# Two attention layers followed by a top-2 mixture of experts

A Trainium2 kernel in Tile, and a series of changes to it. Each change is traced through the code, then its result is given.

The first part handles 512-row segments: layer norm, block-local and dilated attention, gating, and the projections and router logits for the second part, with intermediates kept in DRAM tiles such as `x1_d`, `xn_d` and `qk_d`. After routing, each of four batches gets a pass for score maxima and a pass of causal attention, with queries and keys each split into a rounded part and a residual held in `qk_d`. Python generators for the next batch's projection, the experts and the output stage are wrapped in `Side` objects, and `along` steps them between the pieces of attention, so their instructions interleave in the code's order on the PE, Vector, Scalar and Pool engines. `Places` loads keys and queries into a limited set of tiles as those come free, and `made_qk` records which segments are stored. Data order follows from tracked tile accesses, which become semaphore waits, and slot order follows from each tag's first writes.

## The inputs

The reference program's inputs, by name, type and shape:

~~~text
L0_attn_x: float32 [4, 2048, 256]
L0_attn_Wqkv: float32 [768, 256]
L0_attn_Wout: float32 [256, 256]
L0_ffn_weight_fp8: float32 [256, 256]
L0_ffn_bias: float32 [256]
L0_ffn_input_scale: float32 [1]
L0_ffn_weight_scale: float32 [1]
L1_attn_wq: float32 [256, 256]
L1_attn_bq: float32 [256]
L1_attn_wk: float32 [256, 256]
L1_attn_bk: float32 [256]
L1_attn_wv: float32 [256, 256]
L1_attn_bv: float32 [256]
L1_attn_wo: float32 [256, 256]
L1_attn_bo: float32 [256]
L1_ffn_wg: float32 [256, 8]
L1_ffn_w1: float32 [8, 256, 1024]
L1_ffn_b1: float32 [8, 1024]
L1_ffn_w2: float32 [8, 1024, 256]
L1_ffn_b2: float32 [8, 256]
~~~

## The kernel

This version passes the check below. Parts that the changes do not touch are left out, as marked.

~~~python
from contextlib import ExitStack
import numpy as np
import concourse.bass as bass
import concourse.tile as tile
from concourse import mybir
from concourse._compat import with_exitstack
from concourse.masks import make_identity
F32 = mybir.dt.float32
I32 = mybir.dt.int32
BF16 = mybir.dt.bfloat16
F32R = mybir.dt.float32r
AF = mybir.ActivationFunctionType
ALU = mybir.AluOpType
AX = mybir.AxisListType
PSUM = bass.MemoryType.PSUM
DRAM = bass.MemoryType.DRAM
P = 128
B, M, D = 4, 2048, 256
H, HD = 16, 16
NT = B * M // P
TPB = M // P
SEG, DIL = 512, 8
NSEG = B * M // SEG
SPT = SEG // P
KN = SEG // DIL
BLK = 64
E, HID = 8, 1024
CAP = 2 * (B * M // E)
NSLOT = E * CAP
LN_EPS = 1e-5
FP8_MAX = 448.0
SCALE = HD ** -0.5
NEG = -1e30
def bc(ap, shape):
    return ap.to_broadcast(list(shape))
@with_exitstack
def d2_kernel(ctx: ExitStack, tc: tile.TileContext, t: dict):
# ... lines 38 to 40 left out
    const = ctx.enter_context(tc.tile_pool(name="const", bufs=1))
    dram = ctx.enter_context(tc.tile_pool(name="dram", bufs=1, space=DRAM))
    first = ExitStack()
    ps_sc = first.enter_context(tc.tile_pool(name="ps_sc", bufs=2, space=PSUM))
    ps_mm = first.enter_context(tc.tile_pool(name="ps_mm", bufs=4, space=PSUM))
    def sc_tile():
        return ps_sc.tile([P, 2, 512], F32, tag="sc", name="sc")
    def mm_tile():
        return ps_mm.tile([P, 512], F32, tag="mm", name="mm")
    eout = dram.tile([NSLOT, D], F32, tag="eout", name="eout")
    x1_d = dram.tile([B * M, D], F32, tag="x1_d", name="x1_d")
    xn_d = dram.tile([B * M + 1, D], F32, tag="xn_d", name="xn_d")
    yT_d = dram.tile([NSEG, P, 2, SEG], F32, tag="yT_d", name="yT_d")
    VW = H * (HD + 1) + 15
    xT_d = dram.tile([NSEG, P, 2, SEG], F32, tag="xT_d", name="xT_d")
    qk_d = dram.tile([NSEG, 2, 2, HD, H, SEG], F32, tag="qk_d", name="qk_d")
    nm_d = dram.tile([NSEG, 4, 2, 4 * SEG], F32, tag="nm_d", name="nm_d")
    zm_d = dram.tile([2, 4 * SEG], F32, tag="zm_d", name="zm_d")
    va_d = dram.tile([NSEG, P, SPT, VW], F32, tag="va_d", name="va_d")
    den_d = dram.tile([NSEG, H, SEG], F32, tag="den_d", name="den_d")
    rec_d = dram.tile([NSEG, H, SEG], F32, tag="rec_d", name="rec_d")
# ... lines 62 to 64 left out
    }
    def rows(d, n):
        return d[n * SEG : (n + 1) * SEG, :].rearrange("(a p) d -> p a d", p=P)
    ident = const.tile([P, P], F32, tag="ident", name="ident")
    make_identity(nc, ident)
    nhalf = const.tile([P, NT], F32, tag="nhalf", name="nhalf")
    nc.gpsimd.memset(nhalf, -0.5)
    minus = const.tile([P, SPT], F32, tag="minus", name="minus")
    nc.gpsimd.memset(minus, -1.0)
    gates = const.tile([P, 2, NT], F32, tag="gates", name="gates")
    slot_g = const.tile([P, 2, NT], I32, tag="slot_g", name="slot_g")
    source = const.tile([P, NSLOT // P], I32, tag="source", name="source")
    wqk = const.tile([P, 2, 2 * D], F32, tag="wqk", name="wqk")
    bqk = const.tile([P, 4], F32, tag="bqk", name="bqk")
    pp = ctx.enter_context(tc.tile_pool(name="pp", bufs=2))
    logits = const.tile([P, NT, E], F32, tag="logits", name="logits")
    oh = const.tile([P, 2, NT, E], BF16, tag="oh", name="oh")
    kmax = const.tile([P, 2, NT], F32, tag="kmax", name="kmax")
    erev = const.tile([P, 1, E], F32, tag="erev", name="erev")
# ... lines 84 to 87 left out
    def choose(pool, tiles):
        n = tiles.stop - tiles.start
        FULL = [P, n, E]
        sm = pool.tile(FULL, F32, tag="sm", name="sm")
        key = pool.tile(FULL, F32, tag="key", name="key")
        red = pool.tile([P, n], F32, tag="red", name="red")
        lg = logits[:, tiles, :]
        nc.vector.tensor_reduce(red, lg, AX.X, ALU.max)
        nc.vector.tensor_tensor(sm, lg, bc(red[:, :, None], FULL), ALU.subtract)
        nc.scalar.activation(sm, sm, AF.Exp)
        yield
        nc.vector.tensor_reduce(red, sm, AX.X, ALU.add)
        nc.vector.reciprocal(red, red)
        yield
        nc.vector.tensor_tensor(sm, sm, bc(red[:, :, None], FULL), ALU.mult)
        for k in range(2):
            top, km, hot = gates[:, k, tiles], kmax[:, k, tiles], oh[:, k, tiles, :]
            nc.vector.tensor_reduce(top, sm, AX.X, ALU.max)
            yield
            nc.vector.tensor_tensor(key, sm, bc(top[:, :, None], FULL), ALU.is_equal)
            nc.vector.tensor_tensor(key, key, bc(erev, FULL), ALU.mult)
            yield
            nc.vector.tensor_reduce(km, key, AX.X, ALU.max)
            nc.vector.tensor_tensor(hot, key, bc(km[:, :, None], FULL), ALU.is_equal)
            yield
            if k == 0:
                nc.vector.scalar_tensor_tensor(
                    sm.rearrange("p t e -> p (t e)"), hot.rearrange("p t e -> p (t e)"),
                    -2.0, sm.rearrange("p t e -> p (t e)"), ALU.mult, ALU.add,
                )
        nc.vector.tensor_tensor(red, gates[:, 0, tiles], gates[:, 1, tiles], ALU.add)
        nc.vector.reciprocal(red, red)
        nc.vector.tensor_tensor(
            gates[:, :, tiles], gates[:, :, tiles], bc(red[:, None, :], [P, 2, n]), ALU.mult
        )
        yield
    def load_wT(pool, ap, tag, n=D):
        w = pool.tile([P, 2, n], F32, tag=tag, name=tag)
        nc.scalar.dma_start(out=w, in_=ap.rearrange("(c p) n -> p c n", p=P))
        return w
    def load_row(pool, ap, tag, n):
        w = pool.tile([P, n], F32, tag=tag, name=tag)
        nc.scalar.dma_start(out=w, in_=ap.partition_broadcast(P))
        return w
    def ln_stats(small, x, mv, rstd):
        st = small.tile([P, SPT, 6], F32, tag="bn", name="bn")
        for a in range(SPT):
            nc.vector.bn_stats(st[:, a, :], x[:, a, :])
            nc.vector.bn_aggr(mv[:, a, :], st[:, a, :])
        ve = small.tile([P, SPT], F32, tag="ve", name="ve")
        nc.vector.tensor_scalar(ve, mv[:, :, 1], LN_EPS, None, ALU.add)
        nc.gpsimd.tensor_tensor(rstd, ve, nhalf[:, :SPT], ALU.pow)
    def normalize(out, x, mean, rstd):
        nc.vector.tensor_scalar(out, x, mean, rstd, ALU.subtract, ALU.mult)
    def project(b, bank, late=True, sub=nc.vector):
        for i in range(4 * b, 4 * b + 4):
            xT = pp.tile([P, 2, SEG], F32, tag="xT", name="xT", bufs=1)
            nc.sync.dma_start(out=xT, in_=xT_d[i])
            tab = pp.tile([P, 2, SEG], F32, tag="tab", name="tab", bufs=1)
            nc.sync.dma_start(out=tab, in_=t["rope"][i % 4])
            yield 0
            for cc in range(4):
                pq = bank()
                for c in range(2):
                    nc.tensor.matmul(
                        pq, lhsT=wqk[:, c, cc * P : (cc + 1) * P], rhs=xT[:, c, :],
                        start=(c == 0), stop=(c == 1),
                    )
                    if c == 0 and late:
                        yield -0.95
                if not late:
                    yield 1.9
                hl = pp.tile([P, 2, SEG], F32, tag="hl", name="hl")
                ra = hl[:, 1, :]
                rb = pp.tile([P, SEG], F32, tag="rb", name="rb", bufs=1)
                halves = ((slice(0, 64), slice(64, P)), (slice(64, P), slice(0, 64)))
                if late:
                    pb = hl[:, 0, :]
                    nc.vector.tensor_scalar(pb, pq, bqk[:, cc : cc + 1], None, ALU.add)
                    nc.vector.tensor_tensor(ra, pb, tab[:, 0, :], ALU.mult)
                    for lo, hi in halves:
                        nc.vector.tensor_tensor(rb[lo, :], pb[hi, :], tab[hi, 1, :], ALU.mult)
                else:
                    nc.vector.scalar_tensor_tensor(
                        ra, pq, bqk[:, cc : cc + 1], tab[:, 0, :], ALU.add, ALU.mult
                    )
                    for lo, hi in halves:
                        nc.vector.scalar_tensor_tensor(
                            rb[lo, :], pq[hi, :], bqk[hi, cc : cc + 1], tab[hi, 1, :],
                            ALU.add, ALU.mult,
                        )
                (nc.vector if late else nc.gpsimd).tensor_tensor(ra, ra, rb, ALU.add)
                nc.scalar.copy(hl[:, 0, :].bitcast(F32R), ra)
                sub.tensor_tensor(ra, ra, hl[:, 0, :], ALU.subtract)
                to = qk_d[i, cc // 2].rearrange("p (s f) (c h) n -> c s h f p n", s=2, c=2)
                for part in range(2):
                    for half in range(2):
                        nc.sync.dma_start(
                            out=to[cc % 2, half, :, :, part],
                            in_=hl[64 * half : 64 * half + 64, part, :],
                        )
                yield 0.95 if late else 0
    with ExitStack() as l0:
        w0 = l0.enter_context(tc.tile_pool(name="w0", bufs=1))
        p2 = l0.enter_context(tc.tile_pool(name="l0p2", bufs=2))
        small = l0.enter_context(tc.tile_pool(name="l0small", bufs=4))
# ... lines 194 to 197 left out
        w8 = w0.tile([P, 2, D], BF16, tag="w8", name="w8")
        zscale = w0.tile([P, 1], F32, tag="zscale", name="zscale")
# ... lines 200 to 204 left out
        inv_isc = w0.tile([P, 1], F32, tag="inv_isc", name="inv_isc")
        def scale_params():
            nc.vector.tensor_copy(w8, w8f)
            nc.vector.tensor_scalar(zscale, wsc, isc, 0.5, ALU.mult, ALU.mult)
            nc.vector.tensor_scalar(bias, bias, 0.5, None, ALU.mult)
        hmask = w0.tile([P, 2], F32, tag="hmask", name="hmask")
        dmask = w0.tile([P, 2], F32, tag="dmask", name="dmask")
        zero = w0.tile([1, D], F32, tag="zero", name="zero")
        nc.gpsimd.memset(zero, 0.0)
        def load_masks():
            nc.sync.dma_start(out=hmask, in_=t["hmask"])
            nc.sync.dma_start(out=dmask, in_=t["dmask"])
            nc.sync.dma_start(out=xn_d[B * M :, :], in_=zero)
            nc.sync.dma_start(
                out=zm_d.rearrange("p (r n) -> (p r) n", n=D)[None],
                in_=bc(zero[:, None, :], [1, 8 * SEG // D, D]),
            )
        sel = w0.tile([P, 2, 32], F32, tag="sel", name="sel")
        nc.vector.memset(sel, 0.0)
        def select():
            for c in range(2):
                nc.vector.tensor_copy(sel[:, c, 2 * c : 2 * c + 2], dmask)
        vas = []
        for i in range(2):
            v_ = w0.tile([P, SPT, VW], F32, tag=f"vas{i}", name=f"vas{i}")
            nc.gpsimd.memset(v_, 1.0)
            vas.append(v_)
        STEPS = 8
        plan = {}
        def at(step, f, *args):
            plan.setdefault(step, []).append((f, args))
        def segment(g):
            t0 = STEPS * g
            v = {}
            def load():
                v["x"] = x = p2.tile([P, SPT, D], F32, tag="x", name="x", bufs=6)
                nc.sync.dma_start(out=x, in_=rows(x_d, g))
            def stats(key):
                mv = small.tile([P, SPT, 2], F32, tag="mv" + key, name="mv")
                rstd = small.tile([P, SPT], F32, tag="rstd" + key, name="rstd")
                ln_stats(small, v["x"], mv, rstd)
                v["mv"], v["rstd"] = mv, rstd
            def norm_x():
                v["xn"] = xn = p2.tile([P, SPT, D], F32, tag="xn", name="xn", bufs=1)
                for a in range(SPT):
                    normalize(
                        xn[:, a, :], v["x"][:, a, :], v["mv"][:, a, 0:1], v["rstd"][:, a : a + 1]
                    )
            def norm1():
                mr = small.tile([P, SPT], F32, tag="mr", name="mr")
                nc.gpsimd.tensor_tensor(mr, v["mv"][:, :, 0], v["rstd"], ALU.mult)
                nc.gpsimd.tensor_tensor(mr, mr, minus[:, :SPT], ALU.mult)
                v["mr"] = mr
            def norm_x1():
                v["x1n"] = xn = p2.tile([P, SPT, D], F32, tag="x1n", name="x1n", bufs=1)
                for a in range(SPT):
                    nc.scalar.activation(
                        xn[:, a, :], v["x"][:, a, :], AF.Identity,
                        scale=v["rstd"][:, a : a + 1], bias=v["mr"][:, a : a + 1],
                    )
            def turn_x(c):
                if c == 0:
                    v["xnT"] = p2.tile([P, 2, SEG], F32, tag="xnT", name="xnT")
                    v["xdil"] = p2.tile([P, 2, 2, KN], F32, tag="xdil", name="xdil")
                    v["xs"] = p2.tile([P, 2, SEG], F32, tag="xs", name="xs")
# ... lines 270 to 278 left out
            def to_fp8(half):
# ... lines 280 to 283 left out
                mag = p2.tile([P, 2, SEG], F32, tag="mag", name="mag", bufs=1)
# ... lines 285 to 289 left out
                v["xq"] = xq = p2.tile([P, 2, SEG], BF16, tag="xq", name="xq", bufs=5)
                nc.gpsimd.tensor_tensor(xq, xs, mag, ALU.subtract)
            def q_proj(ec):
                if ec == 0:
                    v["qT"] = p2.tile([P, 2, SEG], F32, tag="qT", name="qT")
                pq = mm_tile()
                for c in range(2):
                    nc.tensor.matmul(
                        pq, lhsT=wqkv[:, c, ec * P : (ec + 1) * P], rhs=v["xnT"][:, c, :],
                        start=(c == 0), stop=(c == 1),
                    )
                nc.scalar.mul(v["qT"][:, ec, :], pq, SCALE)
            def kv_proj():
# ... lines 303 to 316 left out
                v["kbd"] = kbd = p2.tile([P, 2, 2, KN], F32, tag="kbd", name="kbd")
                v["vbd"] = vbd = p2.tile([P, 8, 2, HD], F32, tag="vbd", name="vbd", bufs=3)
# ... lines 319 to 328 left out
            def scores0(ec):
                scs = [sc_tile(), sc_tile()]
                for pr in (2, 3, 0, 1):
                    r0 = 32 * pr
                    nc.tensor.matmul(
                        scs[pr // 2][:, pr % 2, :],
                        lhsT=v["kbd"][r0 : r0 + 32, ec, :, :].rearrange("p u k -> p (u k)"),
                        rhs=v["qT"][r0 : r0 + 32, ec, :], start=True, stop=True,
                    )
                v["sc", ec] = scs
            def weigh(i):
                scv = v["sc", i // 2][i % 2].rearrange("p u (n m) -> p (u n) m", m=BLK)
                cm = small.tile([P, 2 * SEG // BLK], F32, tag="cm", name="cm")
                nc.vector.tensor_reduce(cm, scv, AX.X, ALU.max)
                w = p2.tile([P, 2, SEG], F32, tag="w", name="w", bufs=6)
                nc.vector.tensor_tensor(
                    w.rearrange("p u (n m) -> p (u n) m", m=BLK), scv,
                    bc(cm[:, :, None], [P, 2 * SEG // BLK, BLK]), ALU.subtract,
                )
                nc.scalar.activation(w, w, AF.Exp)
                v["w", i] = w
            def values(c):
# ... lines 351 to 358 left out
                if c == 0:
                    v["num"] = p2.tile([P, 2, SEG], F32, tag="num", name="num")
# ... lines 361 to 371 left out
                v["dn"] = dn = p2.tile([P, SEG], F32, tag="dn", name="dn")
                nc.scalar.copy(dn, den)
            def store_sums():
                dn = v["dn"]
                to = den_d[g].rearrange("(c t u) n -> c u t n", c=2, u=2)
                for c in range(2):
                    for u in range(2):
                        nc.sync.dma_start(out=to[c, u], in_=dn[2 * c + u :: 32, :])
            def sums(stage):
                if stage == 0:
                    v["dc"] = small.tile([P, 64], F32, tag="dc", name="dc")
# ... lines 383 to 394 left out
                elif stage == 3:
                    v["rec"] = p2.tile([P, 2, SEG], F32, tag="rec", name="rec", bufs=1)
# ... lines 397 to 401 left out
                else:
                    v["yT"] = p2.tile([P, 2, SEG], F32, tag="yT", name="yT", bufs=1)
                    nc.vector.tensor_tensor(v["yT"], v["num"], v["rec"], ALU.mult)
            def outputs(p):
# ... lines 406 to 414 left out
                v["z", p] = z = p2.tile([P, 2, D], F32, tag="z", name="z")
# ... lines 416 to 419 left out
                v["s", p] = s = p2.tile([P, 2, D], F32, tag="s", name="s")
                nc.scalar.copy(s, po.rearrange("p (u d) -> p u d", u=2))
            def squash(p):
                v["th", p] = th = p2.tile([P, 2, D], F32, tag="th", name="th")
                nc.scalar.activation(th, v["z", p], AF.Tanh)
            def gate(p):
                z, s, x = v["z", p], v["s", p], v["x"][:, 2 * p : 2 * p + 2, :]
                nc.vector.scalar_tensor_tensor(z, v["th", p], 1.0, z, ALU.add, ALU.mult)
                nc.gpsimd.tensor_tensor(s, s, z, ALU.mult)
                nc.gpsimd.tensor_tensor(x, x, s, ALU.add)
            def store():
                nc.sync.dma_start(out=rows(x1_d, g), in_=v["x"])
            def turn_x1(p):
                if p == 0:
                    v["x1nT"] = p2.tile([P, 2, SEG], F32, tag="x1nT", name="x1nT", bufs=1)
# ... lines 435 to 445 left out
            def values1(a):
                pv = mm_tile()
                for c in range(2):
                    nc.tensor.matmul(
                        pv[:, : D + E], lhsT=v["x1nT"][:, c, a * P : (a + 1) * P],
                        rhs=wvg[:, c, :], start=(c == 0), stop=(c == 1),
                    )
                nc.scalar.copy(
                    vas[g % 2][:, a, : H * (HD + 1)].rearrange("p (h d) -> p h d", d=HD + 1)[:, :, 0:HD],
                    pv[:, :D].rearrange("p (h d) -> p h d", d=HD),
                )
                nc.scalar.copy(logits[:, g * SPT + a, :], pv[:, D : D + E])
            def store_x1n():
                nc.sync.dma_start(out=rows(xn_d, g), in_=v["x1n"])
            def store1():
                nc.sync.dma_start(out=xT_d[g], in_=v["x1nT"])
                nc.sync.dma_start(out=va_d[g], in_=vas[g % 2])
# ... lines 463 to 501 left out
        EARLY = 14
# ... lines 503 to 514 left out
    w1p = ctx.enter_context(tc.tile_pool(name="w1p", bufs=1))
    wo = load_wT(w1p, t["woT"], "wo")
    bo = load_row(w1p, t["bo"], "bo", D)
    ROWS = 4 * HD + 2
    ps = [[w1p.tile([P, 4, SEG], F32, tag=f"{s_}{n}", name=f"{s_}{n}") for n in range(m)]
# ... lines 520 to 522 left out
    VG = 4 * (HD + 1) + 15
    ps.append([w1p.tile([P, SPT, VG], F32, tag=f"va{n}", name=f"va{n}") for n in range(6)])
    made_qk, made_nm = set(), set()
    class Places:
        def __init__(self, free, load, there, phases=(0, 1)):
            self.free, self.load, self.there = list(free), load, there
            self.want = [
                (b, ph, g, i) for b in range(B) for ph in phases for g in range(4)
                for i in range(4)
            ]
            self.at = {}
        def fetch(self):
            while self.want and self.free and self.there(*self.want[0]):
                key = self.want.pop(0)
                self.at[key] = self.free.pop(0)
                self.load(self.at[key], *key)
        def done(self, *key):
            self.free.append(self.at.pop(key))
            self.fetch()
    def load_k(kT, b, ph, g, i):
        src = qk_d[4 * b + i, 1].rearrange("p d h n -> (p d) h n")[:, 4 * g : 4 * g + 4, :]
        for u in range(2):
            nc.sync.dma_start(out=kT[32 * u : 32 * u + 32, :, :], in_=src)
    def load_q(qT, b, ph, g, i):
        for n in range(4):
            nc.sync.dma_start(
                out=qT[HD * n : HD * n + HD, :, :],
                in_=qk_d[4 * b + i, 0, n // 2, :, 4 * g : 4 * g + 4, :],
            )
        nm = nm_d[4 * b + i, g] if ph else zm_d
        nc.sync.dma_start(out=qT[4 * HD : ROWS, :, :], in_=nm.rearrange("p (h n) -> p h n", h=4))
    def load_v(va, b, ph, g, i):
        h0 = 4 * g * (HD + 1)
        nc.sync.dma_start(out=va, in_=va_d[4 * b + i, :, :, h0 : h0 + VG])
# ... lines 557 to 562 left out
    def fetch():
        ks.fetch()
        qs.fetch()
# ... lines 566 to 569 left out
    exp_pool = exs.enter_context(tc.tile_pool(name="ex", bufs=2))
    exp_w = [None] * 4
    def load_w1(e):
        w1 = exp_pool.tile([P, 2, HID], F32, tag="w1", name="w1", bufs=1)
        nc.sync.dma_start(out=w1, in_=t["w1"][e].rearrange("(c p) n -> p c n", p=P))
        b1 = exp_pool.tile([P, 8], F32, tag="b1", name="b1")
        nc.sync.dma_start(out=b1, in_=t["b1"][e])
        exp_w[:2] = w1, b1
    def load_w2(e):
        w2 = exp_pool.tile([P, 8, D], F32, tag="w2", name="w2", bufs=1)
        nc.sync.dma_start(out=w2, in_=t["w2"][e].rearrange("(c p) n -> p c n", p=P))
        b2 = exp_pool.tile([P, D], F32, tag="b2", name="b2", bufs=1)
        nc.sync.dma_start(out=b2, in_=t["b2"][e].partition_broadcast(P))
        exp_w[2:] = w2, b2
    load_w1(0)
    load_w2(0)
    with ExitStack() as rt:
        rp = rt.enter_context(tc.tile_pool(name="route", bufs=1))
        KJ = 2 * NT
        def rtile(shape, tag):
            return rp.tile(shape, F32, tag=tag, name=tag)
# ... lines 591 to 602 left out
        ones = rp.tile([P, P], BF16, tag="ones", name="ones")
        nc.gpsimd.memset(ones, 1.0)
        tri = rp.tile([P, P], BF16, tag="tri", name="tri")
# ... lines 606 to 620 left out
        ahead = rp.tile([P, KJ, E], BF16, tag="ahead", name="ahead")
# ... lines 622 to 641 left out
        loc_i = rp.tile([P, KJ], I32, tag="loc_i", name="loc_i")
# ... lines 643 to 648 left out
        part = rp.tile([P, 2, KJ], I32, tag="part", name="part")
# ... lines 650 to 655 left out
        CT = CAP // P
# ... lines 657 to 665 left out
        NB = 8
        for j0 in range(0, KJ, NB):
            at_col = rp.tile([P, NB, P], F32, tag="at_col", name="at_col", bufs=3)
# ... lines 669 to 673 left out
            at_row = rp.tile([P, NB, P], F32, tag="at_row", name="at_row", bufs=3)
            if j0 // NB % 2:
# ... lines 676 to 680 left out
                nc.scalar.activation(at_row, at_row, AF.Relu, scale=-1.0, bias=one)
            else:
                nc.vector.tensor_tensor(
                    at_row, bc(along_f[:, None, :], [P, NB, P]),
# ... lines 685 to 695 left out
        )
        nc.vector.tensor_tensor(src, src, ps[:, :P], ALU.add)
        nc.vector.tensor_scalar(source, src, -1.0, None, ALU.add)
    with tc.tile_pool(name="bvp", bufs=1) as bvp:
        bvc = bvp.tile([P, 2], F32, tag="bvc", name="bvc")
        nc.scalar.dma_start(out=bvc, in_=t["bv"].rearrange("(c p) -> p c", p=P))
        bvr = bvp.tile([P, 2, P], F32, tag="bvr", name="bvr")
        nc.scalar.copy(bvr, bc(bvc[:, :, None], [P, 2, P]))
        pb = mm_tile()
        for c in range(2):
            nc.tensor.matmul(
                pb[:, :D], lhsT=bvr[:, c, :], rhs=wo[:, c, :], start=(c == 0), stop=(c == 1)
            )
        nc.vector.tensor_tensor(bo, bo, pb[:, :D], ALU.add)
    first.close()
    ps_s = ctx.enter_context(tc.tile_pool(name="ps_s", bufs=3, space=PSUM))
    ps_m = ctx.enter_context(tc.tile_pool(name="ps_m", bufs=2, space=PSUM))
    def pair_tile():
        return ps_s.tile([P, 2, 512], F32, tag="sp", name="sp")
    def one_tile():
        return ps_m.tile([P, 512], F32, tag="so", name="so")
    def projected(b):
        chunks = 0
        for cost in project(b, one_tile):
            if cost > 0:
                chunks += 1
                if chunks % 4 == 0:
                    made_qk.add((b, chunks // 4 - 1))
                    fetch()
            yield cost
    def scores(w, h, lhsT, rhs):
        sp = pair_tile()
        for u in range(2):
            nc.tensor.matmul(
                sp[:, u, :w], lhsT=lhsT[:ROWS, h + u, :].bitcast(F32R),
                rhs=rhs[:ROWS, h + u, :].bitcast(F32R), start=True, stop=True,
            )
        return sp
    class Plan:
        HOP = 0.2
        def __init__(self):
            self.t = dict(PE=0.0, DVE=0.0, ACT=0.0, POOL=0.0)
            self.free, self.turn = [0.0] * 3, 0
        def on(self, engine, cost, after=None):
            start = (self.t["PE"] if after is None else after) + self.HOP
            self.t[engine] = max(self.t[engine], start) + cost
            return self.t[engine]
        def stall(self):
            return self.free[self.turn] + self.HOP - self.t["PE"]
        def scores(self, w):
            self.t["PE"] += max(0.0, self.stall()) + 2 * (0.03 + w / 2400)
            slot, self.turn = self.turn, (self.turn + 1) % 3
            return slot
    plan2 = Plan()
    def maxima(b, feed):
        later, did = [], 0.0
        def turn():
            nonlocal later
            now = [f for k, f in later if k <= 0]
            later = [(k - 1, f) for k, f in later if k > 0]
            for f in now:
                f()
        rows_ = [(q, r) for q in range(4) for r in range(SPT)]
        mps, dgs = {}, {}
        for g, (qb, r) in ((g, x) for g in range(4) for x in rows_):
            qT = qs.at[b, 0, g, qb]
            if r == 0:
                mps[qb] = mrow.tile([P, 4, SPT, 5], F32, tag="mp", name="mp", bufs=3)
            mp = mps[qb]
            if r % 2 == 0:
                dgs[qb] = mrow.tile([P, 4, 2, P], F32, tag="dg", name="dg")
            dg = dgs[qb]
            for kc in (qb, *range(qb)):
                w = SEG if kc < qb else (r + 1) * P
                kT = ks.at[b, 0, g, kc]
                for p in range(2):
                    feed(plan2.stall(), did / MAX_T)
                    did += 1.24 if kc < qb else 0.3 + (r > 0) * (0.17 + 0.267 * r)
                    slot = plan2.scores(w)
                    sp = scores(w, 2 * p, qT[:, :, r * P : (r + 1) * P], kT[:, :, :w])
                    hs = slice(2 * p, 2 * p + 2)
                    if kc < qb:
                        nc.vector.tensor_reduce(mp[:, hs, r, kc], sp, AX.X, ALU.max)
# ... lines 779 to 796 left out
                def diagonal(mp=mp, dg=dg, r=r, qb=qb, masked=masked):
                    nc.vector.tensor_reduce(mp[:, :, r - 1 : r + 1, qb], dg, AX.X, ALU.max)
                    plan2.on("DVE", 1.24, masked)
# ... lines 800 to 806 left out
            nm = mrow.tile([P, 4, SPT], F32, tag="nm", name="nm", bufs=3)
            def whole(nm=nm, mp=mp, qb=qb):
                for rs, n in ((slice(0, 1), qb + 1), (slice(1, SPT), qb + 2)):
                    nc.vector.tensor_reduce(
                        nm[:, :, rs], mp[:, :, rs, :n], AX.X, ALU.max, negate=True
                    )
                    plan2.on("DVE", 0.15, 0.0)
            def spread(nm=nm, g=g, qb=qb):
                tp = one_tile()
                nc.tensor.transpose(tp[:16, :P], nm.rearrange("p h r -> p (h r)"), ident)
                nT = mrow.tile([16, 2, P], F32, tag="nT", name="nT")
                nc.scalar.copy(nT[:, 0, :].bitcast(F32R), tp[:16, :P])
                nc.vector.tensor_tensor(nT[:, 1, :], tp[:16, :P], nT[:, 0, :], ALU.subtract)
                nc.sync.dma_start(
                    out=nm_d[4 * b + qb, g].rearrange("p (x n) -> x p n", n=P), in_=nT
                )
                plan2.t["PE"] += 0.2
                made_nm.add((b, g, qb))
                fetch()
            later.append((2, whole))
            later.append((5, spread))
        while later:
            turn()
            feed(1.0, 1.0)
    def out_rows(yT, rp, s, then=lambda: None):
        po = one_tile()
        for u in range(2):
            a = 2 * rp + u
            for c in range(2):
                nc.tensor.matmul(
                    po[:, u * D : (u + 1) * D], lhsT=yT[:, c, a * P : (a + 1) * P],
                    rhs=wo[:, c, :], start=(c == 0), stop=(c == 1),
                )
                if (u, c) != (1, 1):
                    yield -0.48
        nc.vector.tensor_tensor(
            s, po.rearrange("p (u d) -> p u d", u=2), bc(bo[:, None, :], [P, 2, D]), ALU.add
        )
        then()
        yield 0.48
    def attend(pool, b, ytile, whole):
# ... lines 848 to 854 left out
        def weights(g, qb, kt):
            qT, kT = qs.at[b, 1, g, qb], ks.at[b, 1, g, kt // 4]
            c0 = max(0, kt - 4 * qb) * P
            pt = pool.tile([P, 4, SEG], F32, tag="pt", name="pt", bufs=4)
# ... lines 859 to 877 left out
        def values(g, qb, kt):
# ... lines 879 to 893 left out
            if last:
                avq = pool.tile([P, SEG // 32, 32], F32, tag="avq", name="avq", bufs=1)
                nc.vector.transpose(avq.rearrange("p n d -> p (n d)"), av)
                den = pool.tile([P, SEG // 32], F32, tag="den", name="den")
                nc.vector.reciprocal(den, avq[:, :, HD])
                if g % 2 == 0:
                    yq[qb] = pool.tile(
# ... lines 901 to 919 left out
    def experts(pool):
        per = CAP // 512
        def load_slots(n):
            xd = pool.tile([P, 4, D], F32, tag="xd", name="xd", bufs=1)
            for a in range(4):
                nc.gpsimd.indirect_dma_start(
                    out=xd[:, a, :], out_offset=None, in_=xn_d[:, :],
                    in_offset=bass.IndirectOffsetOnAxis(ap=source[:, 4 * n + a : 4 * n + a + 1], axis=0),
                )
            return xd
        def turn(xd):
            xT = pool.tile([P, 2, 512], F32, tag="xTe", name="xTe", bufs=1)
# ... lines 932 to 946 left out
        yield 0
        xT = yield from turn(xd)
        xd = load_slots(blocks[1])
        for n in blocks:
            w1, b1, w2, b2 = exp_w
            hT = pool.tile([P, 8, 512], F32, tag="hT", name="hT", bufs=1)
            for hc in range(8):
                ph = one_tile()
                for c in range(2):
# ... lines 956 to 959 left out
                    if c == 0:
                        yield -0.95
                if in_attend[0]:
                    nc.vector.tensor_scalar(
                        hT[:, hc, :], ph, b1[:, hc : hc + 1], 0.0, ALU.add, ALU.max
                    )
                else:
                    nc.scalar.activation(hT[:, hc, :], ph, AF.Relu, bias=b1[:, hc : hc + 1])
                    plan2.on("ACT", 0.7)
                yield 0.95
            new = (n + 1) % per == 0 and n + 1 in blocks
            if new:
                load_w1((n + 1) // per)
            ot = pool.tile([P, 4, D], F32, tag="ot", name="ot", bufs=1)
            for ap in range(2):
                po = one_tile()
                for u in range(2):
                    a = 2 * ap + u
                    for hc in range(8):
                        nc.tensor.matmul(
# ... lines 980 to 982 left out
                        if (u, hc) != (1, 7):
                            yield -0.48
                nc.vector.tensor_tensor(
                    ot[:, 2 * ap : 2 * ap + 2, :], po.rearrange("p (u d) -> p u d", u=2),
                    bc(b2[:, None, :], [P, 2, D]), ALU.add,
                )
                plan2.on("DVE", 0.7)
                yield 0.48
                if ap == 0 and n + 1 in blocks:
                    xT = yield from turn(xd)
                    if n + 2 in blocks:
                        xd = load_slots(n + 2)
            nc.sync.dma_start(out=rows(eout, n), in_=ot)
            if new:
                load_w2((n + 1) // per)
    def finish(pool, done):
        old = list(range(4 * (B - 1)))
        last = [4 * (B - 1) + qb for qb in range(4)]
        order = [*old, *last]
        tiles = [(n, a) for n in order for a in range(SPT)]
        got, yTs = [], {}
        def gather():
            if len(got) == len(tiles):
                return
            n, a = tiles[len(got)]
            T = n * SPT + a
            os_ = []
            for k in range(2):
                o = pool.tile([P, D], F32, tag=f"o{k}", name=f"o{k}", bufs=3)
                nc.gpsimd.indirect_dma_start(
                    out=o[:, :], out_offset=None, in_=eout[:, :],
                    in_offset=bass.IndirectOffsetOnAxis(ap=slot_g[:, k, T : T + 1], axis=0),
                )
                os_.append(o)
            got.append(os_)
        def load_y():
            if old:
                n = old.pop(0)
                yTs[n] = pool.tile([P, 2, SEG], F32, tag="fy", name="fy")
                nc.sync.dma_start(out=yTs[n], in_=yT_d[n])
        load_y()
        gather()
        gather()
        for i, n in enumerate(order):
            x1 = pool.tile([P, SPT, D], F32, tag="fx", name="fx", bufs=1)
            nc.sync.dma_start(out=x1, in_=rows(x1_d, n))
            yT = yTs.pop(n, None)
            ss = []
            if yT is not None:
                load_y()
            z = pool.tile([P, SPT, D], F32, tag="fz", name="fz")
            for a in range(SPT):
                T = n * SPT + a
                gather()
                os_ = got[SPT * i + a]
                nc.vector.tensor_scalar(z[:, a, :], os_[0], gates[:, 0, T : T + 1], None, ALU.mult)
                nc.vector.scalar_tensor_tensor(
                    z[:, a, :], os_[1], gates[:, 1, T : T + 1], z[:, a, :], ALU.mult, ALU.add
                )
                if yT is None:
                    yield 0.96
                    continue
                if a % 2 == 0:
                    ss.append(pool.tile([P, 2, D], F32, tag="fs", name="fs"))
                    part = out_rows(yT, a // 2, ss[-1])
                for _ in range(2):
                    yield next(part)
            th = pool.tile([P, SPT, D], F32, tag="th", name="th", bufs=1)
            nc.scalar.activation(th, z, AF.Tanh)
            yield 0
            nc.vector.scalar_tensor_tensor(z, th, 1.0, z, ALU.add, ALU.mult)
            for rp in range(2):
                half = slice(2 * rp, 2 * rp + 2)
                if yT is None:
                    while (n % 4, rp) not in done:
                        yield 1e-6
                    sh = done.pop((n % 4, rp))
                else:
                    sh = ss[rp]
                nc.vector.tensor_tensor(z[:, half, :], z[:, half, :], sh, ALU.mult)
            yield 0
            nc.vector.tensor_tensor(z, z, x1, ALU.add)
            nc.sync.dma_start(out=rows(out_d, n), in_=z)
    ticks = [0]
    class Side:
        def __init__(self, gen, total, pause=0):
            self.gen, self.total, self.pause = gen, total, pause
            self.went, self.over, self.held = 0.0, False, False
            self.rest = 0
        def step(self):
            cost = next(self.gen, None)
            if cost is None:
                self.over, self.held = True, False
                return
            self.went += abs(cost)
            self.held = cost < 0
            if cost == 0:
                self.rest = ticks[0] + self.pause
            plan2.t["PE"] += 1.05 * abs(cost)
        def close(self):
            while self.held:
                self.step()
        def lag(self, share):
            late = self.total * share - self.went
            return 0.0 if self.over or self.rest > ticks[0] else late
        def drain(self):
            while not self.over:
                self.step()
    class Due(Side):
        def __init__(self):
            super().__init__(self.run(), 0.0)
            self.queue = []
        def run(self):
            while True:
                yield from self.queue.pop(0)
        def lag(self, share):
            return 1e9 if self.queue else 0.0
        def drain(self):
            while self.held or self.queue:
                self.step()
    def along(main, total, sides):
        done = 0.0
        for cost in main:
            done += cost
            ticks[0] += 1
            at = min(1.0, done / total)
            left = True
            while left:
                late = [(x.lag(a + (b_ - a) * at), x) for x, a, b_ in sides]
                side = next((x for _, x in late if x.held), None)
                if side is None or max(v for v, _ in late) <= 0:
                    lag, side = max(late, key=lambda lx: lx[0])
                    if lag <= 0:
                        break
                before = side.went
                side.step()
                left = side.went == before
    MAX_T = 16 * (6 * 2.48 + 4 * 0.6 + 3 * 0.34 + 6 * 0.53)
    ATT_T = sum(4 * (4 * qb * 2.1 + 2.1 * 2.5) for qb in range(4))
    PRJ_T = 16 * 1.9
    EXP_T = E * (CAP // 512) * (1.1 + 16 * 0.95 + 32 * 0.48)
    IN_A = 0.055
    IN_M = (1.0 - (B - 1) * IN_A) / B
    order = {mybir.EngineType.PE, mybir.EngineType.DVE, mybir.EngineType.Activation, mybir.EngineType.Pool}
    with tc.manual_schedule(engines=order):
        with exs:
            mrow = exs.enter_context(tc.tile_pool(name="mrow", bufs=2))
            at = exs.enter_context(tc.tile_pool(name="at0", bufs=2))
# ... lines 1131 to 1133 left out
            def feed(us, share):
                if plan2.t["PE"] < 8.0:
                    return
                until = plan2.t["PE"] + us - 0.3
                while not exp.over and plan2.t["PE"] < until and exp.lag(at_e + IN_M * share) > -2.0:
                    exp.step()
            for b in range(B):
                at_e = b * (IN_M + IN_A)
                maxima(b, feed)
                if b + 1 == B:
                    exp.close()
                    due.drain()
                    break
                prj = Side(projected(b + 1), PRJ_T, 4)
                chunk = {}
                def ytile(qb, c):
                    chunk[qb, c] = mrow.tile([P, SEG], F32, tag="yT", name="yT")
                    return chunk[qb, c]
                def keep(qb, c, b=b):
                    nc.sync.dma_start(out=yT_d[4 * b + qb, :, c, :], in_=chunk.pop((qb, c)))
                in_attend[0] = True
                along(
                    attend(at, b, ytile, keep), ATT_T,
                    [
                        (due, 0.0, 0.0), (exp, exp.went / exp.total, at_e + IN_M + IN_A),
                        (prj, 0.0, 1.15),
                    ],
                )
                exp.close()
                prj.drain()
                in_attend[0] = False
            exp.drain()
        at = ctx.enter_context(tc.tile_pool(name="at", bufs=2))
        fp = ctx.enter_context(tc.tile_pool(name="fp", bufs=2))
        done = {}
        yTs = [at.tile([P, 2, SEG], F32, tag=f"yT{qb}", name="yT", bufs=1) for qb in range(4)]
        def project_out(qb, c):
            if c == 0:
                return
            for rp in range(2):
                s = fp.tile([P, 2, D], F32, tag="s", name="s", bufs=5)
                there = lambda key=(qb, rp), s=s: done.update({key: s})
                due.queue.append(out_rows(yTs[qb], rp, s, there))
        fin = Side(finish(fp, done), NSEG * 3.84)
# ... lines 1178 to 1180 left out
def _rope_table():
    f = np.float32
    inv = (f(1) / np.power(f(10000), np.arange(0, HD, 2, dtype=f) / f(HD))).astype(f)
    ang = (np.arange(M, dtype=f)[:, None] * inv).astype(f)
    cos, sin = (np.tile(g(ang).T.astype(f), (16, 1)) for g in (np.cos, np.sin))
    sin[64:] *= -1
    tab = np.stack([cos, sin], axis=1)
    return tab.reshape(P, 2, M // SEG, SEG).transpose(2, 0, 1, 3)
def kernel(**inputs):
# ... lines 1190 to 1220 left out
    for name, v in arrays.items():
        dt = mybir.dt.from_np(v.dtype)
        aps[name[3:-5]] = nc.dram_tensor(name, v.shape, dt, kind="ExternalInput").ap()
    aps["out"] = nc.dram_tensor("out_0_dram", (B, M, D), F32, kind="ExternalOutput").ap()
# ... lines 1225 to 1229 left out
~~~

## The check

Each version is built for the chip and then run in the instruction-level simulator with its race detector on. The run must end, and the outputs must be finite and agree with the reference within bounds. A version can fail by a data race (a PSUM bank conflict among them), a semaphore race, a deadlock, NaN or inf, wrong values, a read of memory that it has not written, or a refusal by the build. The simulator fills memory that was never written with NaN and refuses most reads of bytes that still belong to an earlier tile. Tile gives a tile its slot at its first write; tiles of one tag take their slots in the order in which the code first writes them, while other ready work may be reordered; a deadlock over slots is found when the kernel is built.

## Change 1, to the kernel above

This one passes the check and is taken as given; a later change starts from it.

~~~diff
--- before.py
+++ after.py
@@ -139,6 +139,7 @@
         nc.gpsimd.tensor_tensor(rstd, ve, nhalf[:, :SPT], ALU.pow)
     def normalize(out, x, mean, rstd):
         nc.vector.tensor_scalar(out, x, mean, rstd, ALU.subtract, ALU.mult)
+    NEXT = 1e-3
     def project(b, bank, late=True, sub=nc.vector):
         for i in range(4 * b, 4 * b + 4):
             xT = pp.tile([P, 2, SEG], F32, tag="xT", name="xT", bufs=1)
~~~

## Change 2, on top of change 1

~~~diff
--- before.py
+++ after.py
@@ -178,7 +178,11 @@
                             ALU.add, ALU.mult,
                         )
                 (nc.vector if late else nc.gpsimd).tensor_tensor(ra, ra, rb, ALU.add)
+                if late:
+                    yield NEXT
                 nc.scalar.copy(hl[:, 0, :].bitcast(F32R), ra)
+                if late:
+                    yield NEXT
                 sub.tensor_tensor(ra, ra, hl[:, 0, :], ALU.subtract)
                 to = qk_d[i, cc // 2].rearrange("p (s f) (c h) n -> c s h f p n", s=2, c=2)
                 for part in range(2):
@@ -718,7 +722,7 @@
     def projected(b):
         chunks = 0
         for cost in project(b, one_tile):
-            if cost > 0:
+            if cost > NEXT:
                 chunks += 1
                 if chunks % 4 == 0:
                     made_qk.add((b, chunks // 4 - 1))
@@ -1003,67 +1007,92 @@
         tiles = [(n, a) for n in order for a in range(SPT)]
         got, yTs = [], {}
         def gather():
-            if len(got) == len(tiles):
+            if len(got) == 2 * len(tiles):
                 return
-            n, a = tiles[len(got)]
+            (n, a), k = tiles[len(got) // 2], len(got) % 2
             T = n * SPT + a
-            os_ = []
-            for k in range(2):
-                o = pool.tile([P, D], F32, tag=f"o{k}", name=f"o{k}", bufs=3)
-                nc.gpsimd.indirect_dma_start(
-                    out=o[:, :], out_offset=None, in_=eout[:, :],
-                    in_offset=bass.IndirectOffsetOnAxis(ap=slot_g[:, k, T : T + 1], axis=0),
-                )
-                os_.append(o)
-            got.append(os_)
+            o = pool.tile([P, D], F32, tag=f"o{k}", name=f"o{k}", bufs=3)
+            nc.gpsimd.indirect_dma_start(
+                out=o[:, :], out_offset=None, in_=eout[:, :],
+                in_offset=bass.IndirectOffsetOnAxis(ap=slot_g[:, k, T : T + 1], axis=0),
+            )
+            got.append(o)
         def load_y():
             if old:
                 n = old.pop(0)
                 yTs[n] = pool.tile([P, 2, SEG], F32, tag="fy", name="fy")
                 nc.sync.dma_start(out=yTs[n], in_=yT_d[n])
         load_y()
-        gather()
-        gather()
-        for i, n in enumerate(order):
+        for _ in range(4):
+            gather()
+        def load_x1(n):
             x1 = pool.tile([P, SPT, D], F32, tag="fx", name="fx", bufs=1)
             nc.sync.dma_start(out=x1, in_=rows(x1_d, n))
+            return x1
+        def close(n, z, x1, part):
+            th = pool.tile([P, SPT, D], F32, tag="th", name="th", bufs=1)
+            nc.scalar.activation(th, z, AF.Tanh)
+            yield
+            for rp in range(2):
+                half = slice(2 * rp, 2 * rp + 2)
+                zh = z[:, half, :]
+                nc.vector.scalar_tensor_tensor(zh, th[:, half, :], 1.0, zh, ALU.add, ALU.mult)
+                sh = yield from part(rp)
+                nc.vector.tensor_tensor(zh, zh, sh, ALU.mult)
+                yield
+                nc.vector.tensor_tensor(zh, zh, x1[:, half, :], ALU.add)
+            nc.sync.dma_start(out=rows(out_d, n), in_=z)
+        def wait_for(n):
+            def part(rp):
+                while (n % 4, rp) not in done:
+                    yield
+                return done.pop((n % 4, rp))
+            return part
+        def held_in(ss):
+            def part(rp):
+                return ss[rp]
+                yield
+            return part
+        ending = iter(())
+        for i, n in enumerate(order):
             yT = yTs.pop(n, None)
             ss = []
             if yT is not None:
                 load_y()
+            else:
+                for _ in ending:
+                    pass
+                x1 = load_x1(n)
             z = pool.tile([P, SPT, D], F32, tag="fz", name="fz")
             for a in range(SPT):
                 T = n * SPT + a
                 gather()
-                os_ = got[SPT * i + a]
+                os_ = got[2 * (SPT * i + a) :][:2]
                 nc.vector.tensor_scalar(z[:, a, :], os_[0], gates[:, 0, T : T + 1], None, ALU.mult)
                 nc.vector.scalar_tensor_tensor(
                     z[:, a, :], os_[1], gates[:, 1, T : T + 1], z[:, a, :], ALU.mult, ALU.add
                 )
                 if yT is None:
+                    gather()
                     yield 0.96
                     continue
                 if a % 2 == 0:
-                    ss.append(pool.tile([P, 2, D], F32, tag="fs", name="fs"))
+                    ss.append(pool.tile([P, 2, D], F32, tag="fs", name="fs", bufs=3))
                     part = out_rows(yT, a // 2, ss[-1])
-                for _ in range(2):
-                    yield next(part)
-            th = pool.tile([P, SPT, D], F32, tag="th", name="th", bufs=1)
-            nc.scalar.activation(th, z, AF.Tanh)
-            yield 0
-            nc.vector.scalar_tensor_tensor(z, th, 1.0, z, ALU.add, ALU.mult)
-            for rp in range(2):
-                half = slice(2 * rp, 2 * rp + 2)
-                if yT is None:
-                    while (n % 4, rp) not in done:
-                        yield 1e-6
-                    sh = done.pop((n % 4, rp))
-                else:
-                    sh = ss[rp]
-                nc.vector.tensor_tensor(z[:, half, :], z[:, half, :], sh, ALU.mult)
-            yield 0
-            nc.vector.tensor_tensor(z, z, x1, ALU.add)
-            nc.sync.dma_start(out=rows(out_d, n), in_=z)
+                yield next(part)
+                gather()
+                next(ending, None)
+                yield next(part)
+                next(ending, None)
+                if a == 1:
+                    for _ in ending:
+                        pass
+                    x1 = load_x1(n)
+            if yT is not None:
+                ending = close(n, z, x1, held_in(ss))
+                continue
+            for _ in close(n, z, x1, wait_for(n)):
+                yield 1e-6
     ticks = [0]
     class Side:
         def __init__(self, gen, total, pause=0):
@@ -1079,6 +1108,8 @@
             self.held = cost < 0
             if cost == 0:
                 self.rest = ticks[0] + self.pause
+            elif abs(cost) <= NEXT:
+                self.rest = ticks[0] + 1
             plan2.t["PE"] += 1.05 * abs(cost)
         def close(self):
             while self.held:
@@ -1117,7 +1148,7 @@
                         break
                 before = side.went
                 side.step()
-                left = side.went == before
+                left = side.went - before <= NEXT
     MAX_T = 16 * (6 * 2.48 + 4 * 0.6 + 3 * 0.34 + 6 * 0.53)
     ATT_T = sum(4 * (4 * qb * 2.1 + 2.1 * 2.5) for qb in range(4))
     PRJ_T = 16 * 1.9
~~~

The change adds `NEXT` yields to `project`, splits `gather` into single DMAs, overlaps each old segment's `close` in `finish` with its successor, and adjusts `projected`, `Side.step` and `along`. Two things are to be checked: whether every reader of an `fx`, `fz`, `fs`, `th`, `o0` or `o1` slot is issued before that slot's next writer, and whether `made_qk` gains a segment only after its `qk_d` stores are issued.

Four calls of `gather` run first, so tile j starts with both rows of j+1 requested. Its two calls write `o0` and `o1` of j+2, which with `bufs=3` take the slots of j-1, whose two reads are already issued. `close` of an old segment yields three times and is stepped four times during `a = 0` and `a = 1` of an old successor; that of the last old segment is drained at the head of the next segment, before its `load_x1(n)`. The drain at `a == 1` stands before `x1 = load_x1(n)`, so the single `fx` slot has been read; the next `th` and the `fz` after next are written after that drain. With `bufs=3`, the `fs` written at `a = 1` takes a slot not yet used or that of a tile whose `close` was drained one segment earlier, and the one written at `a = 3` takes a slot not yet used or that of the previous segment's `ss[0]`, whose `close` was drained at `a == 1`.

Per `cc`, `project` yields -0.95, `NEXT`, `NEXT`, 0.95. Only 0.95 passes `cost > NEXT`, so the fourth count follows all 16 stores of the segment, and `made_qk.add` comes after them. An old segment still yields eight costs of size 0.48, and a wait of 1e-6 sets `rest`, which ends the inner loop for that tick.

Verdict: it passes the check.

Result: the version passed the check.

## Change 3, on top of change 2

~~~diff
--- before.py
+++ after.py
@@ -722,7 +722,7 @@
     def projected(b):
         chunks = 0
         for cost in project(b, one_tile):
-            if cost > NEXT:
+            if cost > 0:
                 chunks += 1
                 if chunks % 4 == 0:
                     made_qk.add((b, chunks // 4 - 1))
~~~

The change makes `projected` count every positive cost from `project` as a chunk, where it had counted only costs above `NEXT`. Two things are to be checked: whether `made_qk` receives `(b, i)` only after all stores to `qk_d[4 * b + i]` are issued, and whether `load_k` and `load_q`, called through `fetch`, read only bytes of `qk_d` that have been written.

With `late=True`, each `cc` of `project` yields -0.95, `NEXT`, `NEXT` and 0.95, and its four stores are issued just before the 0.95. Under `cost > 0` three of these count, so a segment gives 12 counts while `chunks % 4 == 0` fires every four. Count 4 is the first `NEXT` of `cc = 1`: `(b, 0)` is added with four of its 16 stores issued and none to its key half, which `cc` 2 and 3 fill. Counts 8 and 12 fall in the first segment and add `(b, 1)` and `(b, 2)`; count 16 falls in the second and adds `(b, 3)`. None of those three has a store issued when it is added.

`fetch()` follows each addition, and `done` calls `self.fetch()` when a place comes free. `load_k` takes 32 rows by 4 heads by 512 columns of `qk_d[4 * b + i, 1]`, which is 65536 values. A load issued ahead of the stores has no writer to wait for; the stores are ordered behind it. It reads a wholly unwritten key block, which is NaN in the simulator.

Verdict: it produces NaN or inf.

Result: the version produced NaN or inf.

~~~text
NonfiniteError: qk_d_71 has 65536 nan elements, 100%
~~~

## Change 4, on top of change 2

~~~diff
--- before.py
+++ after.py
@@ -1108,8 +1108,6 @@
             self.held = cost < 0
             if cost == 0:
                 self.rest = ticks[0] + self.pause
-            elif abs(cost) <= NEXT:
-                self.rest = ticks[0] + 1
             plan2.t["PE"] += 1.05 * abs(cost)
         def close(self):
             while self.held:
@@ -1148,7 +1146,7 @@
                         break
                 before = side.went
                 side.step()
-                left = side.went - before <= NEXT
+                left = side.went == before
     MAX_T = 16 * (6 * 2.48 + 4 * 0.6 + 3 * 0.34 + 6 * 0.53)
     ATT_T = sum(4 * (4 * qb * 2.1 + 2.1 * 2.5) for qb in range(4))
     PRJ_T = 16 * 1.9
~~~

The change removes the one-tick rest that `Side.step` sets after costs up to `NEXT`, and makes `along` repeat its inner loop only when `side.went` is unchanged. Two things are to be checked: whether the inner loop of `along` terminates while `finish` yields `1e-6`, and whether instructions issued between the pieces of `project` leave the slots of `hl` and `rb` in a satisfiable order.

While `finish` waits on `done`, each step yields 1e-6, and `Side.step` adds it to `went`. The total of `fin` is 16 * 3.84 = 61.44, where a float still changes by 1e-6. So `side.went == before` is false, `left` becomes false, and the inner loop ends after that one step; the next tick comes from the attention generator. `due` reports a lag of 1e9 while its queue is filled, so it is chosen ahead of `fin` and fills `done`. The zero cost of `project` still sets `rest` four ticks ahead, which makes its lag 0.

In `project`, `rb` has one slot, and its reader `tensor_tensor(ra, ra, rb, ALU.add)` is issued before the first `NEXT`. `pq` is also read before it, into `pb`, so no PSUM bank of this generator waits for a reader across the gap. `hl` has two slots; the copy, the subtraction and the four stores of one `cc` precede the next `cc`'s first write. Only this generator writes these tags here, so whatever is issued in the gaps, each slot's readers stand before its next writer.

Verdict: it passes the check.

Result: the version passed the check.

## Change 5, on top of change 2

~~~diff
--- before.py
+++ after.py
@@ -178,11 +178,7 @@
                             ALU.add, ALU.mult,
                         )
                 (nc.vector if late else nc.gpsimd).tensor_tensor(ra, ra, rb, ALU.add)
-                if late:
-                    yield NEXT
                 nc.scalar.copy(hl[:, 0, :].bitcast(F32R), ra)
-                if late:
-                    yield NEXT
                 sub.tensor_tensor(ra, ra, hl[:, 0, :], ALU.subtract)
                 to = qk_d[i, cc // 2].rearrange("p (s f) (c h) n -> c s h f p n", s=2, c=2)
                 for part in range(2):
~~~

The change removes the two `NEXT` yields of `project`, so the rotary add, the `F32R` copy and the subtraction are issued in one step. Two things are to be checked: whether `projected` still adds each segment to `made_qk` after its `qk_d` stores are issued, and whether the subtraction into `ra` reads `hl[:, 0, :]` only after `nc.scalar.copy` has written it.

Without the two yields, each `cc` of `project` gives -0.95 after its first matmul and 0.95 after its four stores; each segment opens with a 0. `projected` counts only `cost > NEXT`, which 0.95 alone satisfies, so a segment still gives four counts. The fourth comes after `cc = 3` has issued its stores, so all 16 stores stand ahead of `made_qk.add((b, chunks // 4 - 1))` and the `fetch()` behind it. Loads that follow find their writers already recorded on `qk_d` and wait for them.

The add into `ra` and the subtraction run on the Vector engine, and `nc.scalar.copy` runs on the Scalar engine between them in the code. The Trainium skill's page "Trainium Architecture — The Big Picture" says engines run in parallel and meet only through semaphores. Here the order comes from tracked accesses to tile `hl`: the copy reads `ra` after the add, and the subtraction reads `hl[:, 0, :]`, the same bytes the `F32R` view wrote, after the copy. The copy waits on nothing issued later, so the chain has no circle; the yields had carried no ordering.

Verdict: it passes the check.

Result: the version passed the check.
